# A change to a kernel

A Trainium2 kernel in raw Bass. Each change is traced through the code before it is run; then its result is given, and at the end why.

## The kernel

This version passes the check below. Parts that the changes do not touch are left out, as marked.

~~~python
from contextlib import ExitStack, contextmanager
import concourse.bass as bass
from concourse import mybir
# ... lines 4 to 9 stand in the diff
P = 128
CH = 7
GT = 14
OH = 8
WIN = 448
# ... lines 15 to 18 left out
RW = 256
HALO = 48
MAXIN = 40
DQ = 7
KEY = 8192
ASLOTS = 7
# ... lines 25 to 32 stand in the diff
    def __init__(self, eng, sem):
        self.eng, self.sem, self.n, self.steps = eng, sem, 0, 0
    def __call__(self, ins):
# ... lines 36 to 39 left out
    def loop(self, count, steps):
        base, before = self.n, self.steps
        with self.eng.Fori(0, count) as i:
            self.n = i * steps + base
            yield i
            assert self.steps - before == steps, (self.steps - before, steps)
        self.n = base + steps * count
def gnn_ffn(nc, x, src, dst, edge_weight, g_W1, g_b1, g_W2, g_b2, g_gamma, g_beta,
            gate_w, gate_b, e_W1, e_b1, e_W2, e_b2, out):
    N, D = x.shape
    E = src.shape[0]
    NX, _, H = e_W1.shape
    KC = D // P
    HC = H // P
    NT = -(-N // P)
    TAIL = N - (NT - 1) * P
    NP = NT * P
    NCH = NT // CH
    ET = -(-E // (P * 2 * GT)) * 2 * GT
    NG = ET // GT
    RB = -(-(ET + 2 * GT) // P)
    EC = RB * P
# ... lines 62 to 64 left out
    NW = NP // WIN
    FT = (2 * N + NX * (P - 1)) // P
    assert NT == NCH * CH and NP == NW * WIN and EFULL == RB - 1 and ET % (2 * OH) == 0 and KC == 2
    DT = DG * GT
    DR = DT * P // RW
# ... lines 70 to 74 left out
    RH = HALO + RW + HALO
    HW = RW // 2
    assert HW == P
    BLOCKS = [(b * STEP, (b + 1) * STEP if b < NB - 1 else DT) for b in range(NB)]
    assert all(lo < hi and lo % 2 == 0 for lo, hi in BLOCKS) and NB * STEP <= EC
    assert DR * RW == DT * P and DR <= P and UNITS % ASLOTS == 0
# ... lines 81 to 87 stand in the diff
        def sem(name):
            return ctx.enter_context(nc.semaphore(name))
# ... lines 90 to 95 stand in the diff
        src_rowf, dst_rowf = edge_row[3], edge_row[4]
        dst_lo, dst_hi, dint = edge_row[5], edge_row[6], edge_row[7].bitcast(I32)
        at = 2 * GT * D
        G = arena[:, 0:at]
        S = arena[:, at:at + 2 * GT * P]
# ... lines 101 to 121 left out
        at = 0
        def early(cols, dt=F32):
# ... lines 124 to 141 left out
        int_f = early(2 * RH)
        in_block = early(DT)
        assert at <= KC * NP
# ... lines 145 to 157 stand in the diff
        pad_a, pad_b = [a[:, 0:PAD] for a in padded]
# ... lines 159 to 174 stand in the diff
        xsT, hT, yb, ys = late(2 * D), late(2 * H), late(2 * D), late(4 * D)
        gate_i = late(FT, I32)
        assert max(at, end) <= KC * NP
        edge_cols = sb("edge_cols", 4 * EC)
        srcT = edge_cols[:, 0:EC].bitcast(I32)
        dstT, wT, dst_rel = [edge_cols[:, n * EC:(n + 1) * EC] for n in (1, 2, 3)]
# ... lines 181 to 186 left out
        gstg = sb("gstg", 2, I32)
        iota = sb("iota", WIN)
        offs = sb("offs", NW)
        dcol = sb("dcol", NW)
# ... lines 191 to 198 stand in the diff
        gw = sb("gw", KC * NX)
        b1g, b2g, gam, bet = [sb(n, D) for n in ("b1g", "b2g", "gam", "bet")]
        gb = sb("gb", NX)
        b2e = sb("b2e", NX * D)
        b1e = sb("b1e", NX * HC)
        deg, dinv, mask, rstd, nmr, sc, nb = [sb(n, NT) for n in ("deg", "dinv", "mask", "rstd", "nmr", "sc", "nb")]
        ln = sb("ln", 2 * D)
        mean_b, scale_b = sb("mean_b", D), sb("scale_b", D)
# ... lines 207 to 212 left out
        keep_row, second_exp = sb("keep_row", 1), nmean
        count_w = sb("count_w", 2 * P, BF16)
        below, every = count_w[:, 0:P], count_w[:, P:2 * P]
        cap, capx, endx = sb("cap", NX), sb("capx", NX), sb("endx", NX)
        cap_i = sb("cap_i", NX, I32)
# ... lines 218 to 223 stand in the diff
        def bank(b, cols, n=1):
            return psum[:, b:b + n, :].rearrange("p b f -> p (b f)")[:, 0:cols]
        key_p, iota_p, w_p = bank(7, RH), bank(7, RH + P)[:, RH:RH + P], bank(3, RH)
        ld_edges, ld_const, ld_exp = sem("ld_edges"), sem("ld_const"), sem("ld_exp")
        ld_x = [sem(f"ld_x{n}") for n in range(NCH)]
# ... lines 229 to 234 left out
        b1_turned = sem("b1_turned")
# ... lines 236 to 250 left out
        s_ready, summed, added, agg_done = sem("s_ready"), sem("summed"), sem("added"), sem("agg_done")
        gen_staged, gen_turn, gen_gathered = sem("gen_staged"), sem("gen_turn"), sem("gen_gathered")
        sem_gen_chain, fast_chain = sem("gen_chain"), sem("fast_chain")
        gen_s, gen_summed, gen_added = sem("gen_s"), sem("gen_summed"), sem("gen_added")
        lin_done, lin_used = sem("lin_done"), sem("lin_used")
        src_ready = sem("src_ready")
# ... lines 257 to 272 stand in the diff
        added_out = [sem(f"added_out{n}") for n in range(4)]
        xs_in = [sem(f"xs_in{n}") for n in range(XSLOTS // 2)]
# ... lines 275 to 322 left out
        SLOT_CH = [(NCH + 1) // 2, NCH // 2]
# ... lines 324 to 333 left out
        def by_eights(eng, step):
# ... lines 335 to 339 left out
            for j in range(XSLOTS * FFN_TURNS, FT):
                step(j, j % XSLOTS)
        def slot(n):
            return ring[:, n * D:(n + 1) * D]
        def turned(j):
            return bank((0, 1, 3, 4, 5, 6, 7)[j], D)
# ... lines 346 to 352 stand in the diff
        def tile3(ap, n=CH):
            return ap.rearrange("p (t d) -> p t d", t=n)
        with nc.Block() as block:
            @block.sync
            def _(sp):
# ... lines 358 to 368 left out
                for a, r in ((src, src_h), (dst, dst_h)):
                    rows = a[0:(DR + 1) * RW].rearrange("(p e) -> p e", e=RW)
                    sp.dma_start(r[0:DR, HALO:HALO + RW], rows[0:DR, :]).then_inc(ld_rows, 16)
                    sp.dma_start(r[0:DR, HALO + RW:RH], rows[1:DR + 1, 0:HALO]).then_inc(ld_rows, 16)
                    sp.dma_start(r[1:DR, 0:HALO], rows[0:DR - 1, RW - HALO:RW]).then_inc(ld_rows, 16)
                rows = edge_weight[0:DR * RW].rearrange("(p e) -> p e", e=RW)
                sp.dma_start(w_h[0:DR, HALO:HALO + RW], rows).then_inc(ld_rows, 16)
                sp.dma_start(w_h[0:DR - 1, HALO + RW:RH], rows[1:DR, 0:HALO]).then_inc(ld_rows, 16)
                def load_x():
                    for c in range(NCH):
                        if c < NCH - 1:
                            sp.dma_start(tile3(X[:, c * CH * D:(c + 1) * CH * D]), rows_of(x, c)).then_inc(ld_x[c], 16)
# ... lines 381 to 392 left out
                general = sp.value_load(flag_i[0:1, 0:1], min_val=0, max_val=1)
# ... lines 394 to 411 left out
                for c in range(NCH):
                    sp.wait_ge(y0_dve, Y_DVE * (c + 1))
                    sp.wait_ge(y0_act, (CH - Y_DVE) * (c + 1))
                    sp.dma_start(rows_of(y_tab[0], c), tile3(X[:, c * CH * D:(c + 1) * CH * D])).then_inc(y_stored[c % 2], 16)
# ... lines 416 to 418 left out
                for c in range(NCH):
                    for t, m in LAST_STORES if c == NCH - 1 else ((0, CH),):
                        t += CH * c
                        sp.wait_ge(y_ready, t + m)
                        sp.dma_start(y_tab[1][t * P:(t + m) * P, :].rearrange("(t p) d -> p t d", p=P),
                                     tile3(X[:, t * D:(t + m) * D], m)).then_inc(y_stored[c % 2], 16)
# ... lines 425 to 431 left out
                sp.dma_start(X[TAIL:P, (NT - 1) * D:NT * D], zeros[TAIL:P, :]).then_inc(ld_x[NCH - 1], 16)
                sp.wait_ge(agg_done, 2)
# ... lines 434 to 436 left out
                for c in range(NCH):
                    sp.wait_ge(lb_used, c + 1)
                    if c < NCH - 1:
                        sp.dma_start(rows_of(out, c), tile3(X[:, c * CH * D:(c + 1) * CH * D])).then_inc(total_set, 16)
                    else:
# ... lines 442 to 452 stand in the diff
                        sp.wait_ge(h_done, n - 3)
                    sp.dma_start(w1s[:, n % 4 * KC * H:(n % 4 + 1) * KC * H].rearrange("p (c h) -> p c h", c=KC),
                                 e_W1[bass.ds(e, 1), :, :].rearrange("e (c p) h -> p (e c) h", p=P)).then_inc(w1_in[n % 4], 16)
                sp.wait_ge(b1_turned, 2)
# ... lines 457 to 460 left out
                for u in range(4):
                    sp.wait_ge(added_out[u], 16 * len(range(u, FT, 4)) + 16)
            @block.gpsimd
            def _(pool):
                chain = Chain(pool, pool_chain)
                g = nc.gpsimd
# ... lines 467 to 474 stand in the diff
                g.memset(every, 1.0)
                g.memset(ones[:, :], 1.0)
                chain(g.memset(not_pad[:, :], 0.0))
                g.affine_select(out=ident[:, :], in_=ident[:, :], compare_op=ALU.not_equal, fill=1.0, base=0,
                                pattern=[[-1, P]], channel_multiplier=1)
# ... lines 480 to 483 left out
                g.iota(spare_at, [[P, DT]], base=0, channel_multiplier=1,
                       allow_small_or_imprecise_dtypes=True).then_inc(cells_at, 1)
                g.affine_select(out=not_pad[:, :], in_=not_pad[:, :], compare_op=ALU.is_gt, fill=-1.0, base=TAIL,
                                pattern=[[0, P]], channel_multiplier=-1).then_inc(consts_set, 1)
                def take_turn(sem_turn, n, at=0):
                    pool.wait_ge(sem_turn, n)
                    g.tensor_tensor(turns[:, at:at + 1], zeros[:, 0:1], zeros[:, 1:2], ALU.add).then_inc(sem_turn, 1)
# ... lines 491 to 493 left out
                general = pool.value_load(flag_i[0:1, 0:1], min_val=0, max_val=1)
# ... lines 495 to 505 left out
                for layer in range(2):
                    for n in range(2):
                        pool.wait_ge(y_stored[n], stored(n, layer))
                    with pool.If(general == 0):
                        for k in range(GG):
# ... lines 511 to 514 left out
                            for j in range(GT):
                                n, t = k % 2 * GT + j, (DG + k) * GT + j
                                pool.indirect_dma_start(
                                    G[:, n * D:(n + 1) * D], None, y_tab[layer],
                                    bass.IndirectOffsetOnAxis(srcT[:, t:t + 1], 0)).then_inc(gathered[n // 2], 16)
                    with pool.Else():
                        with pool.Fori(0, ET) as i:
                            pool.wait_ge(gen_staged, i + (ET * layer + 1))
                            take_turn(gen_turn, i + (ET * layer + 1))
                            pool.indirect_dma_start(
# ... lines 525 to 559 stand in the diff
                    u = n % XSLOTS
                    if n >= XSLOTS:
                        pool.wait_ge(f_turned, n - XSLOTS + 1)
                        pool.wait_ge(row_weights, (n - XSLOTS) * 3 + 2)
                    pool.indirect_dma_start(xs[:, u * DX:(u + 1) * DX], None, rows_x,
                                            bass.IndirectOffsetOnAxis(slot_i[:, n:n + 1], 0)).then_inc(xs_in[u // 2], 16)
# ... lines 566 to 591 left out
            def _(act):
# ... lines 593 to 620 left out
                for c in range(NCH):
                    for j in range(Y_DVE, CH):
                        t = CH * c + j
                        a.activation(X[:, t * D:(t + 1) * D], X[:, t * D:(t + 1) * D], ACT.Identity,
                                     bias=nb[:, t:t + 1], scale=sc[:, t:t + 1]).then_inc(y0_act, 1)
                def relu(i):
                    t = FINISH[0][0][i]
                    act.wait_ge(lin_used, i + 1)
                    a.activation(X[:, t * D:(t + 1) * D], tmp[:, (i % 2) * D:(i % 2 + 1) * D], ACT.Relu,
                                 scale=dinv[:, t:t + 1]).then_inc(y_ready, 1)
# ... lines 631 to 646 left out
                general = act.value_load(flag_i[0:1, 0:1], min_val=0, max_val=1)
# ... lines 648 to 665 left out
                def norm_x(c):
# ... lines 667 to 669 left out
                    for j in range(CH):
                        q = c * CH + j
                        a.activation(slot(c % 2 * CH + j), X[:, q * D:(q + 1) * D], ACT.Identity,
                                     bias=nmr[:, q:q + 1], scale=rstd[:, q:q + 1]).then_inc(ln_ready, 1)
                def copy_turned(c):
                    for j in range(CH):
                        q = c * CH + j
                        act.wait_ge(n_turned, q + 1)
                        a.activation(acc[:, :, q * P:(q + 1) * P], turned(j).rearrange("p (c n) -> p c n", c=KC),
                                     ACT.Copy).then_inc(n_copied, 1)
                act.wait_ge(agg_done, 2)
                norm_x(0)
                act.wait_ge(var_set, 3)
                a.activation(sd_b, scale_b[:, :], ACT.Sqrt).then_inc(sd_set, 1)
                norm_x(1)
                for c in range(NCH):
                    act.wait_ge(lb_used, c + 1)
# ... lines 687 to 690 left out
                    for q in range(c * CH, (c + 1) * CH):
                        if q >= 12:
                            act.wait_ge(squared, q - 11)
                        a.activation(squares[q % 12], X[:, q * D:(q + 1) * D], ACT.Square,
                                     accum_out=ssq[:, q:q + 1]).then_inc(squared, 1)
                act.wait_ge(var_set, 4)
                a.activation(rstd[:, :], rstd[:, :], ACT.Sqrt).then_inc(sd_set, 1)
                act.wait_ge(lmax_set, 1)
# ... lines 699 to 722 stand in the diff
                    if not isinstance(j, int) or j >= 1:
                        act.wait_ge(o_done, j)
                    for c in range(HC):
                        ins = a.activation(hT[:, slot * H + c * P:slot * H + (c + 1) * P],
# ... lines 727 to 734 stand in the diff
                    if not isinstance(j, int):
                        act.wait_ge(added_out[y], (j - y) * 4 + 16)
                    elif j >= 4:
# ... lines 738 to 743 stand in the diff
            @block.vector
            def _(dve):
                chain, gen_chain, chain_fast = [Chain(dve, x) for x in (dve_chain, sem_gen_chain, fast_chain)]
# ... lines 747 to 751 left out
                v.memset(X[:, (NT - 1) * D:NT * D], 0.0).then_inc(pads_set, 1)
                v.memset(zeros[:, :], 0.0).then_inc(pads_set, 1)
# ... lines 754 to 758 left out
                dve.sem_inc(gen_added, 1)
# ... lines 760 to 763 left out
                v.tensor_copy(dstT[:, :], bank(0, EC, 2)).then_inc(dstT_set, 1)
# ... lines 765 to 784 left out
                seen, first = int_f[0:DR, 0:RH], int_f[0:DR, RH:2 * RH]
# ... lines 786 to 881 left out
                general = dve.value_load(flag_i[0:1, 0:1], min_val=0, max_val=1)
# ... lines 883 to 987 left out
                def set_shift(chain):
                    t = FINISH[1][0][0]
                    rows = acc[:, :, t * P:(t + 1) * P]
# ... lines 991 to 994 left out
                    v.tensor_copy(z_sum.rearrange("p (c n) -> p c n", c=KC), rows).then_inc(z_added, 1)
                    v.tensor_copy(dscr[:, :], zeros[:, 0:1]).then_inc(shift_set, 1)
                def finish_rest(layer, first, chain):
                    for i in range(first, NT):
                        if layer == 1 and i == 1:
                            set_shift(chain)
                        finish(layer, i)
                    if layer == 0:
                        for i in range(NT - TURN_LAG, NT):
                            take_self(1, i, FINISH[0][0][i], 6)
                    else:
                        add_square(NT - 1)
                def aggregate(layer):
                    if layer == 0:
                        for n in range(SETS):
                            dve.wait_ge(self_turned, min(4 * n + 4, NT))
                            for t in range(4 * n, min(4 * n + 4, NT), 2):
                                m = min(2, NT - t)
                                v.tensor_copy(acc[:, :, t * P:(t + m) * P].rearrange("p c (t n) -> p c t n", n=P),
# ... lines 1014 to 1020 stand in the diff
                                v.tensor_scalar(S[:, n * P:(n + 1) * P], iota[:, 0:P], dst_rel[:, t:t + 1],
                                                wT[:, t:t + 1], ALU.is_equal, ALU.mult).then_inc(s_ready, 1)
                        def base_of(k):
                            return dve.value_load(base_i[0:1, k:k + 1], min_val=0, max_val=NP - P)
                        def add_block(b):
# ... lines 1026 to 1030 left out
                            v.tensor_tensor(a, a, psum[:, 6:8, 0:BW], ALU.add).then_inc(dense_added, 1)
# ... lines 1032 to 1057 left out
                            for i in FINISH[layer][1][k]:
                                finish(layer, i)
                            add_group(k)
# ... lines 1061 to 1080 stand in the diff
                chain(v.tensor_scalar(mean_b[:, :], bank(6, D), 1.0 / N, None, ALU.mult))
                chain(v.tensor_tensor(scale_b[:, :], mean_b[:, :], mean_b[:, :], ALU.mult))
                chain(v.scalar_tensor_tensor(out=scale_b[:, :], in0=bank(7, D), scalar=1.0 / N, in1=scale_b[:, :],
                                             op0=ALU.mult, op1=ALU.subtract))
                chain(v.tensor_scalar(scale_b[:, :], scale_b[:, :], 0.0, BN_EPS, ALU.max, ALU.add))
                v.tensor_copy(dscr[:, :], zeros[:, 0:1]).then_inc(var_set, 1)
                dve.wait_ge(sd_set, 3)
                chain(v.reciprocal(scale_b[:, :], sd_b))
                chain(v.tensor_tensor(scale_b[:, :], scale_b[:, :], gam[:, :], ALU.mult))
                chain(v.tensor_tensor(mean_b[:, :], mean_b[:, :], scale_b[:, :], ALU.mult))
                v.tensor_tensor(bet[:, :], bet[:, :], mean_b[:, :], ALU.subtract).then_inc(bn_set, 1)
                for c in range(NCH):
# ... lines 1093 to 1104 stand in the diff
                    xc = X[:, c * CH * D:(c + 1) * CH * D]
                    v.scalar_tensor_tensor(out=xc, in0=ring[:, n0:n0 + CH * D], scalar=0.0, in1=xc,
                                           op0=ALU.max, op1=ALU.add).then_inc(lb_used, 1)
# ... lines 1108 to 1113 left out
                def tt(o, i0, i1, op):
                    chain(v.tensor_tensor(o, i0, i1, op))
                for j in range(CH):
                    q = (NCH - 1) * CH + j
# ... lines 1118 to 1123 stand in the diff
                chain(v.tensor_copy(nmr[:, :], gated[:, :, NX]))
                tt(mask[:, :], nmr[:, :], nmr[:, :], ALU.mult)
                chain(v.scalar_tensor_tensor(out=rstd[:, :], in0=ssq[:, :], scalar=1.0 / D, in1=mask[:, :],
                                             op0=ALU.mult, op1=ALU.subtract))
                v.tensor_scalar(rstd[:, :], rstd[:, :], 0.0, LN_EPS, ALU.max, ALU.add).then_inc(var_set, 1)
# ... lines 1129 to 1141 stand in the diff
                v.tensor_scalar(by_choice[:, :, 1], red[:, :], -1.0, float(NX), ALU.mult, ALU.add)
                tt(by_tile(sel1), by_tile(sA), per_tile(red), ALU.is_equal)
                dve.wait_ge(exp_done, 1)
                chain(v.scalar_tensor_tensor(out=prob[:, :], in0=sel1[:, :], scalar=-3e38, in1=prob[:, :],
                                             op0=ALU.mult, op1=ALU.add))
                v.tensor_reduce(cw2[:, :], by_tile(prob), AX_X, ALU.max).then_inc(lmax_set, 1)
# ... lines 1148 to 1165 left out
                v.tensor_copy(dscr[:, :], zeros[:, 0:1]).then_inc(choice_set, 1)
# ... lines 1167 to 1181 left out
                v.tensor_copy(dscr[:, :], zeros[:, 0:1]).then_inc(choice_set, 1)
# ... lines 1183 to 1190 left out
                chain(v.tensor_copy(pos_i, pos[:, :]))
                chain(v.tensor_scalar(sel1[:, 0:2 * NT].bitcast(I32), pos_i, P - 1, None, ALU.bitwise_and))
                chain(v.tensor_scalar(sel2[:, 0:2 * NT].bitcast(I32), pos_i, P.bit_length() - 1, None,
                                      ALU.logical_shift_right))
                v.tensor_copy(pos_hi, sel2[:, 0:2 * NT].bitcast(I32))
                chain(v.tensor_copy(pos_lo, sel1[:, 0:2 * NT].bitcast(I32)))
                dve.wait_ge(iota7_set, 1)
                for c in range(2 * NCH):
                    if c >= HOTS:
                        dve.wait_ge(hot_used, c - HOTS + 1)
                    rows, at, node = hot_parts(c)
                    by_slot = iota7.rearrange("p (n t) -> p n t", t=CH)
                    v.tensor_tensor(at, by_slot[:, 0:FT], pos_hi[:, rows].unsqueeze(1).broadcast_to([P, FT, CH]),
                                    ALU.is_equal).then_inc(hot_at, 1)
# ... lines 1205 to 1218 stand in the diff
                chain(v.tensor_scalar(sB[:, 1:FT], sB[:, 1:FT], 16.0, None, ALU.mult))
                v.tensor_copy(gate_i[:, 1:FT], sB[:, 1:FT]).then_inc(slots_set, 1)
                def expert_of(j):
                    return dve.value_load(texp_i[0:1, bass.ds(j, 1)], min_val=0, max_val=NX - 1)
                def take_in(j, u):
                    static = isinstance(j, int)
# ... lines 1225 to 1229 left out
                    for k in range(2):
                        w = u * DX + D + 2 * k
                        v.tensor_scalar(wab[:, u % 2 * 2 + k:u % 2 * 2 + k + 1], xs[:, w + 1:w + 2], texp_f[:, bass.ds(j, 1)],
                                        xs[:, w:w + 1], ALU.is_equal, ALU.mult).then_inc(row_weights, 1)
# ... lines 1234 to 1236 left out
                    v.tensor_tensor(wcol[:, u % 4:u % 4 + 1], wab[:, u % 2 * 2:u % 2 * 2 + 1], wab[:, u % 2 * 2 + 1:u % 2 * 2 + 2], ALU.add).then_inc(row_weights, 1)
                def ffn_step(j, u):
                    static = isinstance(j, int)
# ... lines 1240 to 1245 left out
                    v.tensor_tensor(yb[:, (u % 2) * D:(u % 2 + 1) * D], bank(4 + u % 2, D),
                                    b2e[:, bass.ds(e * D, D)], ALU.add).then_inc(yb_ready, 1)
# ... lines 1248 to 1251 left out
            def _(pe):
# ... lines 1253 to 1271 left out
                general = pe.value_load(flag_i[0:1, 0:1], min_val=0, max_val=1)
# ... lines 1273 to 1301 left out
                with pe.Else():
# ... lines 1303 to 1311 left out
                    m.matmul(bank(7, NT), ident[:, :], zeros[:, 0:NT], start=False, stop=True,
                             skip_group_check=True).then_inc(deg_done, 1)
# ... lines 1314 to 1459 left out
                def turn_normed(c, j):
                    q = c * CH + j
                    if j == 0:
                        pe.wait_ge(lb_used, c + 1)
# ... lines 1464 to 1479 left out
                            gate(c * CH + j - lag)
                m.matmul(bank(3, 8), ident[:, :], zeros[:, 0:8], start=True, stop=True).then_inc(logit_done, 1)
                pe.wait_ge(member_set, 1)
                m.matmul(bank(4, T8), every, member, start=True, stop=True)
# ... lines 1484 to 1505 stand in the diff
                    ins.then_inc(f_turned, 1)
                def hidden(j, s, s4):
                    pe.wait_ge(w1_in[s4], j // 4 * 16 + 16 if isinstance(j, int) else (j - s4) * 4 + 16)
# ... lines 1509 to 1515 left out
                def output(j, s, e):
                    pe.wait_ge(h_act, j + 1)
                    for c in range(HC):
# ... lines 1519 to 1534 stand in the diff
                        pe.wait_ge(yb_ready, j - 1)
                    output(j, u % 2, e)
# ... lines 1537 to 1557 left out
~~~

## The check

Each version is built for the chip and then run in the instruction-level simulator with its race detector on. The run must end, and the outputs must be finite and agree with the reference within bounds. A version can fail by a data race, a semaphore race, a deadlock, NaN or inf, wrong values, a read of memory that it has not written, or a refusal by the build. The simulator fills memory that was never written with NaN and refuses most reads of bytes that still belong to an earlier tile. The race detector takes semaphore waits and drains, with what follows from them, as order. Queue order serves between TensorE's matmuls and transposes, except in the row-tile case below; on another engine it does not order a compute instruction's write after an earlier compute instruction's read, whatever the distance. It also counts as data races, when nothing orders them, two engines on one PSUM bank and 32-partition quadrant, reads included; two matmuls from different row tiles of one tiling mode into one bank and quadrant; and two Pool instructions in which different Q7 cores both read or both write the same 16 partitions, the cores being counted from each operand's start partition. A wait on an engine's compute instruction covers its earlier compute instructions. Most reads of SBUF or PSUM bytes last written under another tensor's name are refused, padding included.

## Change 1, to the kernel above

~~~diff
--- before.py
+++ after.py
@@ -4,6 +4,7 @@
 F32 = mybir.dt.float32
 I32 = mybir.dt.int32
 BF16 = mybir.dt.bfloat16
+F16 = mybir.dt.float16
 ALU = mybir.AluOpType
 ACT = mybir.ActivationFunctionType
 AX_X = mybir.AxisListType.X
@@ -25,8 +26,8 @@
 XSLOTS = 8
 XLEAD = 6
 SLACK = 80
-SCALED = 3
 HOTS = 3
+PART = 2
 LN_EPS = 1e-05
 BN_EPS = 1e-05
 class Chain:
@@ -81,7 +82,7 @@
     assert CELLS + DT * P < 2 ** 24 and MAXIN % 8 == 0 and MAXIN < HALO
     pairs = nc.dram_tensor("pair_weights", (CELLS + DT * P, 1), F32, kind="Internal").ap()
     y_tab = [nc.dram_tensor(f"conv{n}_rows", (NP, D), F32, kind="Internal").ap() for n in range(2)]
-    rows_x = nc.dram_tensor("rows_for_experts", (NP + P, D + 4), F32, kind="Internal").ap()
+    rows_x = nc.dram_tensor("rows_for_experts", (NP + P, D + 6), F32, kind="Internal").ap()
     with ExitStack() as ctx:
         def sb(name, cols, dt=F32):
             return ctx.enter_context(nc.sbuf_tensor(name, [P, cols], dt))
@@ -90,6 +91,7 @@
         X = sb("X", NT * D)
         ACC = sb("ACC", KC * NP)
         arena = sb("arena", NX * (KC * H + HC * D))
+        tmp = sb("tmp", 2 * D)
         acc = ACC[:, :].rearrange("p (c n) -> p c n", c=KC)
         edge_row = [arena[:, n * EC:(n + 1) * EC] for n in range(8)]
         src_row, dst_row, w_row = edge_row[0].bitcast(I32), edge_row[1].bitcast(I32), edge_row[2]
@@ -145,13 +147,14 @@
         at = 0
         def late(cols, dt=F32):
             nonlocal at
-            n = -(-cols // 2) if dt == BF16 else cols
+            n = -(-cols // 2) if dt in (BF16, F16) else cols
             at += n
             a = ACC[:, at - n:at]
             return a if dt == F32 else a.bitcast(dt)[:, 0:cols]
-        DX = D + 4
+        DX = D + 6
         T8 = NT * NX
-        XN = late(2 * CH * DX)
+        PARTS = -(-NCH // PART)
+        assert P * PART * CH <= 2 ** 11 and PARTS * FT <= 512
         PAD = 32 * NX
         prob, sel1, sel2, expd = [late(T8) for _ in range(4)]
         padded = [late(PAD + T8) for _ in range(2)]
@@ -159,16 +162,17 @@
         sA, sB = [a[:, PAD:PAD + T8] for a in padded]
         ends = [late(2 * NX) for _ in range(2)]
         member = prob[:, 0:-(-T8 // 2)].bitcast(BF16)[:, 0:T8]
-        pos, texp_f, texp_i, tile_past = late(2 * NT), late(FT), late(FT, I32), late(FT)
-        choice = late(4 * NT)
-        tile_b = late(2 * NT, BF16)
+        pos, texp_f, texp_i, tile_past = late(2 * NT), late(FT), late(FT, I32), late(FT * (NX - 1))
+        choice = late(6 * NT)
+        node_at = tmp[:, CH * P // 2:CH * P // 2 + NT].bitcast(F16)
+        by_part = padded[1][:, 0:PARTS * FT]
         pos_i = prob[:, 0:2 * NT].bitcast(I32)
         pos_lo, pos_hi = [prob[:, n * NT:(n + 1) * NT].bitcast(BF16) for n in (2, 3)]
         slot_i = prob[:, 4 * NT:4 * NT + FT].bitcast(I32)
         ffn_at = at
-        hot_lo = [late(CH * P, BF16) for _ in range(HOTS)]
-        hot_hi = [late(CH * FT, BF16) for _ in range(HOTS)]
-        hot_node = [late(CH * 2 * FT, BF16) for _ in range(HOTS)]
+        hot_lo = [late(CH * P, F16) for _ in range(HOTS)]
+        hot_hi = [late(CH * FT, F16) for _ in range(HOTS)]
+        hot_node = [late(CH * FT, F16) for _ in range(HOTS)]
         end = at
         at = ffn_at
         xs = late(XSLOTS * DX)
@@ -191,8 +195,7 @@
         ident, ones, not_pad = [sb(n, P) for n in ("ident", "ones", "not_pad")]
         zeros = sb("zeros", D)
         turns = sb("turns", 4)
-        tmp = sb("tmp", 2 * D)
-        rank8, place, spare = sb("rank8", NX), sb("place", 1), sb("spare", 1)
+        rank8, spare = sb("rank8", NX), sb("spare", 1)
         iota7 = tmp[:, 0:CH * P // 2].bitcast(BF16)
         tile_at = sb("tile_at", FT)
         W1g, W2g = sb("W1g", KC * D), sb("W2g", KC * D)
@@ -218,6 +221,7 @@
         wab, wcol = sb("wab", 4), sb("wcol", 4)
         dscr = sb("dscr", 1)
         NC = NX + 1
+        node_f = sb("node_f", 2 * NT)
         gate_mean = sb("gate_mean", KC * NC)
         squares = [G[:, 4 * KC * H + n * D:4 * KC * H + (n + 1) * D] for n in range(12)]
         psum = ctx.enter_context(nc.psum_tensor("psum", [P, 8, 512], F32))
@@ -257,16 +261,16 @@
         z_added, pads_cut = sem("z_added"), sem("pads_cut")
         sum_done, sq_ready, sq_used = sem("sum_done"), sem("sq_ready"), sem("sq_used")
         first_mean, shift_set, bn_set = sem("first_mean"), sem("shift_set"), sem("bn_set")
-        ln_ready, lb_ready, lb_used = [sem(n) for n in ("ln_ready", "lb_ready", "lb_used")]
+        ln_ready, lb_used = [sem(n) for n in ("ln_ready", "lb_used")]
         squared = sem("squared")
         n_turned, n_copied, logit_done = [sem(n) for n in ("n_turned", "n_copied", "logit_done")]
         lmax_set, exp_done = sem("lmax_set"), sem("exp_done")
         member_set, rank_done = sem("member_set"), sem("rank_done")
-        xn_ready, choice_set, choice_in = sem("xn_ready"), sem("choice_set"), sem("choice_in")
-        xn_stored = [sem(f"xn_stored{n}") for n in range(2)]
+        choice_set = sem("choice_set")
+        x_stored, choice_stored, x_normed = sem("x_stored"), sem("choice_stored"), sem("x_normed")
         total_set, iota7_set = sem("total_set"), sem("iota7_set")
         hot_ready, hot_used, slots_done = sem("hot_ready"), sem("hot_used"), sem("slots_done")
-        hot_at, hot_place, hot_tile = sem("hot_at"), sem("hot_place"), sem("hot_tile")
+        hot_at, hot_set = sem("hot_at"), sem("hot_set")
         slots_set, row_weights, yb_ready = [
             sem(n) for n in ("slots_set", "row_weights", "yb_ready")]
         may_add = sem("may_add")
@@ -346,7 +350,7 @@
         def hot_parts(c):
             rows = slice(c * CH, (c + 1) * CH)
             at = hot_hi[c % HOTS].rearrange("p (n t) -> p n t", t=CH)
-            node = hot_node[c % HOTS].rearrange("p (k n t) -> p k n t", t=CH, k=2)
+            node = hot_node[c % HOTS].rearrange("p (n t) -> p n t", t=CH)
             return rows, at, node
         def rows_of(table, c, tiles=CH):
             return table[bass.ds(c * (CH * P), tiles * P), :].rearrange("(t p) d -> p t d", p=P)
@@ -442,11 +446,10 @@
                         t0 = (NT - 1) * D
                         sp.dma_start(rows_of(out, c, CH - 1), tile3(X[:, c * CH * D:t0], CH - 1)).then_inc(total_set, 16)
                         sp.dma_start(out[(NT - 1) * P:N, :], X[0:TAIL, t0:t0 + D]).then_inc(total_set, 16)
-                for c in range(NCH):
-                    sp.wait_ge(xn_ready, CH * (c + 1))
-                    sp.wait_ge(choice_in, c + 1)
-                    r0 = (c % 2) * CH * DX
-                    sp.dma_start(rows_of(rows_x, c), tile3(XN[:, r0:r0 + CH * DX])).then_inc(xn_stored[c % 2], 16)
+                    sp.dma_start(rows_of(rows_x, c)[:, :, 0:D], tile3(X[:, c * CH * D:(c + 1) * CH * D])).then_inc(x_stored, 16)
+                sp.wait_ge(choice_set, 1)
+                sp.dma_start(rows_x[0:NP, D:DX].rearrange("(t p) k -> p t k", p=P),
+                             choice.rearrange("p (t k) -> p t k", k=6)).then_inc(choice_stored, 16)
                 def first_weights(n):
                     e = sp.value_load(texp_i[0:1, n:n + 1], min_val=0, max_val=NX - 1)
                     if n >= 4:
@@ -467,8 +470,7 @@
                 g.iota(iota[:, :], [[1, WIN]], base=0, channel_multiplier=0, allow_small_or_imprecise_dtypes=True)
                 g.iota(offs[:, :], [[-WIN, NW]], base=0, channel_multiplier=0, allow_small_or_imprecise_dtypes=True)
                 g.iota(rank8[:, :], [[-1, NX]], base=NX, channel_multiplier=0, allow_small_or_imprecise_dtypes=True)
-                g.iota(place[:, :], [[0, 1]], base=0, channel_multiplier=1, allow_small_or_imprecise_dtypes=True)
-                g.iota(spare[:, :], [[0, 1]], base=NP + P, channel_multiplier=1, allow_small_or_imprecise_dtypes=True)
+                g.iota(spare[:, :], [[0, 1]], base=NP + 1, channel_multiplier=1, allow_small_or_imprecise_dtypes=True)
                 g.iota(tile_at[:, :], [[P, FT]], base=0, channel_multiplier=0, allow_small_or_imprecise_dtypes=True)
                 g.memset(ident[:, :], 0.0)
                 g.memset(below, -1.0)
@@ -525,35 +527,25 @@
                                 G[:, 0:D], None, y_tab[layer],
                                 bass.IndirectOffsetOnAxis(gstg[:, 0:1], 0)).then_inc(gen_gathered, 16)
                 pool.wait_ge(bn_set, 1)
-                for c in range(NCH):
-                    for t in range(c * CH, c * CH + SCALED if c else 0):
-                        rows = acc[:, :, t * P:(t + 1) * P]
-                        g.tensor_tensor(rows, rows, scale_b[:, :].rearrange("p (c n) -> p c n", c=KC),
-                                        ALU.mult).then_inc(lb_ready, 1)
-                    for j in range(CH):
-                        pool.wait_ge(ln_ready, c * CH + j + 1)
-                        a = slot(c % 2 * CH + j)
-                        g.tensor_tensor(a, a, bet[:, :], ALU.add).then_inc(lb_ready, 1)
-                pool.wait_ge(logit_done, 1)
                 g.iota(iota7.rearrange("p (n t) -> p n t", t=CH), [[1, P], [0, CH]], base=0, channel_multiplier=0,
                        allow_small_or_imprecise_dtypes=True)
-                g.iota(tile_b.rearrange("p (k t) -> p k t", k=2), [[0, 2], [1, NT]], base=1, channel_multiplier=0,
-                       allow_small_or_imprecise_dtypes=True).then_inc(iota7_set, 1)
-                pool.wait_ge(choice_set, 1)
-                for c in range(NCH):
-                    if c >= 2:
-                        pool.wait_ge(xn_stored[c % 2], 16 * (c // 2))
-                    g.tensor_copy(tile3(XN[:, (c % 2) * CH * DX:(c % 2 + 1) * CH * DX])[:, :, D:DX],
-                                  choice[:, 4 * CH * c:4 * CH * (c + 1)].rearrange("p (t k) -> p t k", k=4)
-                                  ).then_inc(choice_in, 1)
+                both = node_f[:, :].rearrange("p (k t) -> p k t", k=2)
+                whole = NT // (PART * CH) * PART * CH
+                for half in range(2):
+                    g.iota(both[:, half, 0:whole].rearrange("p (s t) -> p s t", t=PART * CH),
+                           [[0, whole // (PART * CH)], [P, PART * CH]], base=1, channel_multiplier=1,
+                           allow_small_or_imprecise_dtypes=True)
+                chain(g.iota(both[:, :, whole:NT], [[0, 2], [P, NT - whole]], base=1, channel_multiplier=1,
+                             allow_small_or_imprecise_dtypes=True))
+                g.tensor_copy(node_at, node_f[:, :]).then_inc(iota7_set, 1)
                 pool.wait_ge(choice_set, 2)
-                chain(g.tensor_scalar(texp_f[:, :], tile_at[:, :], endx[:, 0:1], None, ALU.is_ge))
-                for e in range(1, NX - 1):
-                    chain(g.tensor_scalar(tile_past[:, :], tile_at[:, :], endx[:, e:e + 1], None, ALU.is_ge))
-                    chain(g.tensor_tensor(texp_f[:, :], texp_f[:, :], tile_past[:, :], ALU.add))
+                past = tile_past.rearrange("p (n e) -> p n e", e=NX - 1)
+                chain(g.tensor_tensor(past, tile_at[:, :].unsqueeze(2).broadcast_to([P, FT, NX - 1]),
+                                      endx[:, 0:NX - 1].unsqueeze(1).broadcast_to([P, FT, NX - 1]), ALU.is_ge))
+                chain(g.tensor_reduce(texp_f[:, :], past, AX_X, ALU.add))
                 g.tensor_copy(texp_i[:, :], texp_f[:, :]).then_inc(b1_turned, 1)
-                for n in range(2):
-                    pool.wait_ge(xn_stored[n], 16 * SLOT_CH[n])
+                pool.wait_ge(x_stored, 16 * NCH)
+                pool.wait_ge(choice_stored, 16)
                 pool.wait_ge(spare_zeroed, 32)
                 pool.wait_ge(total_set, 16 * (NCH + 1))
                 def gather(n):
@@ -699,24 +691,8 @@
                 a.activation(expd[:, :], prob[:, :], ACT.Exp).then_inc(exp_done, 1)
                 act.wait_ge(lmax_set, 2)
                 a.activation(second_exp[:, :], cw2[:, :], ACT.Exp).then_inc(exp_done, 1)
-                def expert_rows(c):
-                    if c >= 2:
-                        act.wait_ge(xn_stored[c % 2], 16 * (c // 2))
-                    for j in range(CH):
-                        n, t = (c % 2) * CH + j, CH * c + j
-                        a.activation(XN[:, n * DX:n * DX + D], X[:, t * D:(t + 1) * D], ACT.Identity,
-                                     bias=nmr[:, t:t + 1], scale=rstd[:, t:t + 1]).then_inc(xn_ready, 1)
-                def places(c):
-                    _, at, node = hot_parts(c)
-                    act.wait_ge(hot_at, c + 1)
-                    a.activation(node[:, 0], at, ACT.Copy,
-                                 scale=place[:, 0:1]).then_inc(hot_place, 1)
-                for c in range(NCH - 2):
-                    expert_rows(c)
-                for c in range(2 * NCH):
-                    places(c)
-                    if c in (2, 5):
-                        expert_rows(NCH - 2 + c // 3)
+                act.wait_ge(squared, NT)
+                a.activation(squares[0][:, 0:1], zeros[:, 0:1], ACT.Gelu)
                 def gelu(j, slot):
                     e = act.value_load(texp_i[0:1, bass.ds(j, 1)], min_val=0, max_val=NX - 1)
                     act.wait_ge(h_done, j + 1)
@@ -727,8 +703,19 @@
                                            psum[:, 2 + slot, c * P:(c + 1) * P], ACT.Gelu,
                                            bias=b1e[:, bass.ds(e * HC + c, 1)])
                     ins.then_inc(h_act, 1)
+                def norm_rows(n, u, turn_of_pair):
+                    if u % 2 == 0:
+                        act.wait_ge(xs_in[u // 2], turn_of_pair)
+                    row = xs[:, u * DX:(u + 1) * DX]
+                    a.activation(row[:, 0:D], row[:, 0:D], ACT.Identity, bias=row[:, D + 5:D + 6],
+                                 scale=row[:, D + 4:D + 5]).then_inc(x_normed, 1)
                 def ffn_step(j, u):
-                    if not isinstance(j, int) or j + 1 < FT:
+                    static = isinstance(j, int)
+                    if not static or j + 3 < FT:
+                        into = (u + 3) % XSLOTS
+                        norm_rows(j + 3, into, (j + 3) // XSLOTS * 32 + 16 * min(2, FT - j - 3) if static else
+                                  (j - u) * (32 // XSLOTS) + 32 * ((u + 3) // XSLOTS + 1))
+                    if not static or j + 1 < FT:
                         gelu(j + 1, (u + 1) % 2)
                     act.wait_ge(yb_ready, j + 1)
                     y = u % 4
@@ -738,6 +725,8 @@
                         act.wait_ge(added_out[y], j // 4 * 16 + 16)
                     a.activation(ys[:, y * D:(y + 1) * D], yb[:, (u % 2) * D:(u % 2 + 1) * D], ACT.Copy,
                                  scale=wcol[:, y:y + 1]).then_inc(ys_ready, 1)
+                for n in range(3):
+                    norm_rows(n, n, 32)
                 act.wait_ge(b1_turned, 2)
                 gelu(0, 0)
                 by_eights(act, ffn_step)
@@ -1014,7 +1003,21 @@
                                               bank(t // 2 % 6, m * D).rearrange("p (t c n) -> p c t n", c=KC, n=P)
                                               ).then_inc(self_added, m)
                     dve.wait_ge(self_added, NT * (layer + 1))
-                    with dve.If(general == 0):
+                    with dve.If(general == 1):
+                        with gen_chain.loop(ET, 1) as i:
+                            v.tensor_copy(gstg[:, 0:1], srcT[:, bass.ds(i, 1)]).then_inc(gen_staged, 1)
+                            gen_chain(v.tensor_scalar(dcol[:, :], offs[:, :], dstT[:, bass.ds(i, 1)], None, ALU.add))
+                            for w in range(NW):
+                                v.tensor_scalar(S[:, 0:WIN], iota[:, :], dcol[:, w:w + 1], wT[:, bass.ds(i, 1)],
+                                                ALU.is_equal, ALU.mult).then_inc(gen_s, 1)
+                                dve.wait_ge(gen_summed, i * NW + (ET * NW * layer + w + 1))
+                                dve.wait_ge(gen_added, i * NW + (ET * NW * layer + w + 1))
+                                a = acc[:, :, w * WIN:(w + 1) * WIN]
+                                v.tensor_tensor(a, a, psum[:, 0:2, 0:WIN], ALU.add).then_inc(gen_added, 1)
+                        dve.wait_ge(gen_added, 1 + ET * NW * (layer + 1))
+                        v.memset(dscr[:, :], 0.0).then_inc(agg_done, 1)
+                        finish_rest(layer, 0, gen_chain)
+                    with dve.Else():
                         def build(k):
                             for j in range(GT):
                                 n, t = k % 2 * GT + j, (DG + k) * GT + j
@@ -1061,20 +1064,6 @@
                         dve.wait_ge(added, GG * (layer + 1))
                         v.memset(dscr[:, :], 0.0).then_inc(agg_done, 1)
                         finish_rest(layer, NT - len(FINISH[layer][2]), chain_fast)
-                    with dve.Else():
-                        with gen_chain.loop(ET, 1) as i:
-                            v.tensor_copy(gstg[:, 0:1], srcT[:, bass.ds(i, 1)]).then_inc(gen_staged, 1)
-                            gen_chain(v.tensor_scalar(dcol[:, :], offs[:, :], dstT[:, bass.ds(i, 1)], None, ALU.add))
-                            for w in range(NW):
-                                v.tensor_scalar(S[:, 0:WIN], iota[:, :], dcol[:, w:w + 1], wT[:, bass.ds(i, 1)],
-                                                ALU.is_equal, ALU.mult).then_inc(gen_s, 1)
-                                dve.wait_ge(gen_summed, i * NW + (ET * NW * layer + w + 1))
-                                dve.wait_ge(gen_added, i * NW + (ET * NW * layer + w + 1))
-                                a = acc[:, :, w * WIN:(w + 1) * WIN]
-                                v.tensor_tensor(a, a, psum[:, 0:2, 0:WIN], ALU.add).then_inc(gen_added, 1)
-                        dve.wait_ge(gen_added, 1 + ET * NW * (layer + 1))
-                        v.memset(dscr[:, :], 0.0).then_inc(agg_done, 1)
-                        finish_rest(layer, 0, gen_chain)
                 aggregate(0)
                 aggregate(1)
                 dve.wait_ge(sum_done, 2)
@@ -1093,12 +1082,11 @@
                     n0 = c % 2 * CH * D
                     l3 = tile3(ring[:, n0:n0 + CH * D])
                     conv = [acc[:, k, c * CH * P:(c + 1) * CH * P].rearrange("p (t n) -> p t n", n=P) for k in range(KC)]
-                    own = SCALED if c else 0
                     for k in range(KC):
-                        ins = v.tensor_tensor(conv[k][:, own:], conv[k][:, own:], scale_b[:, k * P:(k + 1) * P].unsqueeze(1).broadcast_to(
-                            [P, CH - own, P]), ALU.mult)
-                    chain(ins)
-                    dve.wait_ge(lb_ready, CH * (c + 1) + SCALED * c)
+                        v.tensor_tensor(conv[k], conv[k], scale_b[:, k * P:(k + 1) * P].unsqueeze(1).broadcast_to([P, CH, P]), ALU.mult)
+                    dve.wait_ge(bn_set, 1)
+                    dve.wait_ge(ln_ready, CH * (c + 1))
+                    chain(v.tensor_tensor(l3, l3, bet[:, :].unsqueeze(1).broadcast_to([P, CH, D]), ALU.add))
                     for k in range(KC):
                         ins = v.tensor_tensor(l3[:, :, k * P:(k + 1) * P], l3[:, :, k * P:(k + 1) * P], conv[k], ALU.add)
                     chain(ins)
@@ -1118,6 +1106,7 @@
                     dve.wait_ge(n_turned, q + 1)
                     v.tensor_copy(acc[:, :, q * P:(q + 1) * P], turned(j).rearrange("p (c n) -> p c n", c=KC)
                                   ).then_inc(n_copied, 1)
+                by_choice = choice.rearrange("p (t k) -> p t k", k=6)
                 dve.wait_ge(squared, NT)
                 dve.wait_ge(logit_done, 1)
                 gated = bank(2, NT * NC).rearrange("p (t e) -> p t e", e=NC)
@@ -1129,13 +1118,13 @@
                 dve.wait_ge(sd_set, 4)
                 chain(v.reciprocal(mask[:, :], rstd[:, :]))
                 tt(by_tile(prob), gated[:, :, 0:NX], per_tile(mask), ALU.mult)
-                v.tensor_copy(rstd[:, :], mask[:, :])
-                v.scalar_tensor_tensor(out=nmr[:, :], in0=nmr[:, :], scalar=-1.0, in1=mask[:, :], op0=ALU.mult, op1=ALU.mult)
+                v.tensor_copy(by_choice[:, :, 4], mask[:, :])
+                v.scalar_tensor_tensor(out=by_choice[:, :, 5], in0=nmr[:, :], scalar=-1.0, in1=mask[:, :],
+                                       op0=ALU.mult, op1=ALU.mult)
                 tt(by_tile(prob), by_tile(prob), per_expert(gb), ALU.add)
                 chain(v.tensor_reduce(red[:, :], by_tile(prob), AX_X, ALU.max))
                 v.tensor_tensor(by_tile(prob), by_tile(prob), per_tile(red), ALU.subtract).then_inc(lmax_set, 1)
                 dve.wait_ge(lmax_set, 1)
-                by_choice = choice.rearrange("p (t k) -> p t k", k=4)
                 chain(v.scalar_tensor_tensor(out=by_tile(sA), in0=by_tile(prob), scalar=0.0, in1=per_expert(rank8),
                                              op0=ALU.is_equal, op1=ALU.mult))
                 chain(v.tensor_reduce(red[:, :], by_tile(sA), AX_X, ALU.max))
@@ -1205,14 +1194,21 @@
                     v.tensor_tensor(hot_lo[c % HOTS].rearrange("p (n t) -> p n t", t=CH), by_slot,
                                     pos_lo[:, rows].unsqueeze(1).broadcast_to([P, P, CH]), ALU.is_equal).then_inc(hot_ready, 1)
                     dve.wait_ge(hot_at, c + 1)
-                    v.tensor_tensor(node[:, 1], at, tile_b[:, rows].unsqueeze(1).broadcast_to([P, FT, CH]),
-                                    ALU.mult).then_inc(hot_tile, 1)
+                    v.tensor_tensor(node, at, node_at[:, rows].unsqueeze(1).broadcast_to([P, FT, CH]),
+                                    ALU.mult).then_inc(hot_set, 1)
+                part_at = wab[:, 0:PARTS]
+                chain(v.tensor_scalar(part_at, iota[:, 0:PARTS], float(P * PART * CH), None, ALU.mult))
                 dve.wait_ge(slots_done, 1)
-                node_lo, node_hi = [bank(5, 2 * FT)[:, k * FT:(k + 1) * FT] for k in range(2)]
-                v.tensor_scalar(sA[:, 0:FT], node_hi, 0.5, spare[:, 0:1], ALU.is_lt, ALU.mult)
-                chain(v.tensor_scalar(sB[:, 0:FT], node_hi, float(P), float(-P), ALU.mult, ALU.add))
-                chain(v.tensor_tensor(sA[:, 0:FT], sA[:, 0:FT], node_lo, ALU.add))
-                chain(v.tensor_tensor(sel1[:, 0:FT], sA[:, 0:FT], sB[:, 0:FT], ALU.add))
+                found, sums_of = bank(5, PARTS * FT), by_part[:, :]
+                chain(v.scalar_tensor_tensor(out=sums_of.rearrange("p (s n) -> p s n", s=PARTS),
+                                             in0=found.rearrange("p (s n) -> p s n", s=PARTS), scalar=0.5,
+                                             in1=part_at.unsqueeze(2).broadcast_to([P, PARTS, FT]),
+                                             op0=ALU.is_gt, op1=ALU.mult))
+                chain(v.tensor_tensor(sums_of, sums_of, found, ALU.add))
+                chain(v.tensor_reduce(sA[:, 0:FT], sums_of.rearrange("p (s n) -> p n s", s=PARTS), AX_X, ALU.add))
+                chain(v.tensor_scalar(sB[:, 0:FT], sA[:, 0:FT], 0.5, spare[:, 0:1], ALU.is_lt, ALU.mult))
+                chain(v.scalar_tensor_tensor(out=sel1[:, 0:FT], in0=sA[:, 0:FT], scalar=-1.0, in1=sB[:, 0:FT],
+                                             op0=ALU.add, op1=ALU.add))
                 v.tensor_copy(slot_i, sel1[:, 0:FT]).then_inc(slots_set, 1)
                 dve.wait_ge(b1_turned, 2)
                 chain(v.tensor_tensor(sB[:, 1:FT], texp_f[:, 1:FT], texp_f[:, 0:FT - 1], ALU.not_equal))
@@ -1484,22 +1480,22 @@
                 m.matmul(bank(3, T8), below, member, start=True, stop=True).then_inc(rank_done, 1)
                 for c in range(2 * NCH):
                     pe.wait_ge(hot_ready, c + 1)
-                    pe.wait_ge(hot_place, c + 1)
-                    pe.wait_ge(hot_tile, c + 1)
+                    pe.wait_ge(hot_set, c + 1)
                     lo = hot_lo[c % HOTS].rearrange("p (n t) -> p n t", t=CH)
                     _, _, node = hot_parts(c)
+                    part = c % NCH // PART
+                    first, last = c == part * PART, c == NCH + min((part + 1) * PART, NCH) - 1
                     for j in range(CH):
-                        ins = m.matmul(bank(5, 2 * FT).rearrange("p (k n) -> p k n", k=2), lo[:, :, j], node[:, :, :, j], start=(c + j == 0),
-                                       stop=(c == 2 * NCH - 1 and j == CH - 1))
+                        ins = m.matmul(bank(5, PARTS * FT)[:, part * FT:(part + 1) * FT], lo[:, :, j], node[:, :, j],
+                                       start=first and j == 0, stop=last and j == CH - 1, skip_group_check=True)
                     ins.then_inc(hot_used, 1)
                 m.matmul(bank(3, 8), ident[:, :], zeros[:, 0:8], start=True, stop=True).then_inc(slots_done, 1)
                 pe.wait_ge(b1_turned, 2)
                 pe.wait_ge(ld_exp, 16 * NX)
                 def expert_of(j):
                     return pe.value_load(texp_i[0:1, bass.ds(j, 1)], min_val=0, max_val=NX - 1)
-                def turn_x(j, u, turn_of_pair):
-                    if u % 2 == 0:
-                        pe.wait_ge(xs_in[u // 2], turn_of_pair)
+                def turn_x(j, u):
+                    pe.wait_ge(x_normed, j + 1)
                     for k in range(KC):
                         ins = m.transpose(bank(u % 2, D)[:, k * P:(k + 1) * P],
                                           xs[:, u * DX + k * P:u * DX + (k + 1) * P], ident[:, :])
@@ -1519,16 +1515,14 @@
                         ins = m.matmul(bank(4 + s, D), hT[:, s * H + c * P:s * H + (c + 1) * P],
                                        w2e[:, bass.ds(e * (HC * D) + c * D, D)], start=(c == 0), stop=(c == HC - 1))
                     ins.then_inc(o_done, 1)
-                turn_x(0, 0, 32)
-                turn_x(1, 1, 32)
+                turn_x(0, 0)
+                turn_x(1, 1)
                 hidden(0, 0, 0)
                 def ffn_step(j, u):
                     static = isinstance(j, int)
                     e = expert_of(j)
                     if not static or j + 2 < FT:
-                        into = (u + 2) % XSLOTS
-                        turn_x(j + 2, into, (j + 2) // XSLOTS * 32 + 16 * min(2, FT - j - 2) if static else
-                               (j - u) * (32 // XSLOTS) + 32 * ((u + 2) // XSLOTS + 1))
+                        turn_x(j + 2, (u + 2) % XSLOTS)
                     if not static or j + 1 < FT:
                         hidden(j + 1, (u + 1) % 2, (u + 1) % 4)
                     if not static or j >= 2:
~~~

### Trace

1. Hunks in order.
 - Adds `F16` and `PART = 2`, drops `SCALED`.
 - `rows_x` rows widen to D+6.
 - `tmp` is declared earlier.
 - The late layout in `ACC` loses `XN`. `tile_past` and `choice` grow, `node_at` (fp16) sits in `tmp`, and `by_part` is in `padded[1]`. The hot buffers become fp16 and `hot_node` halves.
 - `place` goes and `node_f` arrives.
 - Semaphores: `lb_ready`, `xn_ready`, `choice_in`, `xn_stored`, `hot_place`, `hot_tile` go. `x_stored`, `choice_stored`, `x_normed`, `hot_set` come.
 - `hot_parts` changes to 3-D.
 - sync stores raw `X`, then `choice`.
 - Pool drops its batch-norm share, builds `node_at`, and makes `texp_f` by compare and reduce.
 - ACT drops `expert_rows` and `places`, and gains a Gelu warm-up and `norm_rows`.
 - DVE swaps the If/Else arms, takes all scaling, writes statistics into `choice`, makes one product, and decodes in parts.
 - PE accumulates `PARTS` groups in bank 5 and waits on `x_normed`.

2. Sizes. N is not printed. KC=2 gives D=256. With NX=8 and H=512 assumed, the old late region fits in 2*NP columns only from about NCH=7 (old total about 12,435 of 12,544). `bank(2, NT * NC)` stops NCH at 8. NCH=7 is used below: NT=49, FT about 104, PARTS=4. The new late end is about 4208 + 5272 = 9480 columns, below 12,544. `tmp` holds 448 + 49 = 497 of 512 columns. `wab` has 4 columns for PARTS=4. `padded[1]` has 648 columns for 416. At NCH=8, `whole` equals NT and the remainder iota would be empty; the printed lines do not settle NCH.

3. Does fp16 keep node numbers exact? They are p + 128*t + 1 with t at most 13, so at most 1792. The assertion `P * PART * CH <= 2 ** 11` bounds them below fp16's first gap. Chunks 6 and 13 use t from 0 to 6 in the last part through `both[:, :, whole:NT]`. The values close.

4. May Pool write `iota7` and `node_at` in `tmp` after `bn_set` rather than after `logit_done`? The printed ACT readers of `tmp` are `relu`, issued before ACT's third `sd_set` increment. DVE waits `sd_set` 3 before raising `bn_set`, and its own `tmp` work precedes that. DVE reads `node_at` after `iota7_set` 1, raised on the Pool copy, whose input is covered by the `chain` on the last iota. Closed on printed accesses.

5. Batch norm on DVE. Both `conv[k]` products precede `chain(v.tensor_tensor(l3, ...))`, whose wait covers them. `ln_ready` reaches 7(c+1) before `l3` is read, and `bn_set` orders `bet`. The adds into `l3` follow the chain. No reader is left waiting on `lb_ready` in the printed code.

6. Store and gather of raw rows. sync waits `lb_used` c+1 before storing `X`, giving `x_stored` 16 per chunk, and Pool waits 16*NCH. `choice_set` 1 follows the DVE writes of columns 4 and 5, and `choice_stored` 16 is awaited. Node rows are thus complete. For spare rows, sA=0 gives -1 + NP+1+p = NP+p, within NP+P rows. Whether their columns D+4 and D+5 are zeroed depends on the `spare_zeroed` stores, which are left out.

7. `norm_rows` writes `xs` in place after `xs_in`. For n=0, 1, 2 the waits are 32 on pair 0 and 32 on pair 1. For j=0 it handles row 3, odd and covered by the pair. For j=5 it handles row 8, slot 0, value 64, both in the static form and in (j-u)*4 + 32*(8//8+1) = 64. PE waits `x_normed` j+1, and Pool refills after `f_turned`. No cycle appears, since gathers run ahead by `XLEAD`, six rows.

8. Gelu warm-up: `a.activation(squares[0][:, 0:1], zeros[:, 0:1], ACT.Gelu)`. ACT waited `squared` NT, so its own earlier write is ordered. `squares` lies in the arena at 4*KC*H. Whether an expert-weight load released by `squared` covers that column is in lines left out. It stays an open possible race, not a finding.

9. Hot products: `hot_at` c+1 orders `at` before the node product, and `hot_set` and `hot_ready` precede the PE reads. For c at least 3, `hot_used` c-2 protects the slot. Removing `hot_place` removes all its waits too. Closed.

10. PE groups in bank 5. The lines are `part = c % NCH // PART`, `first = c == part * PART`, and `start=first and j == 0`. With NCH=7:
 - c=0,1: part 0, start at c=0.
 - c=2,3: part 1, start at c=2.
 - c=4,5: part 2, start at c=4.
 - c=6: part 3, start at c=6.
 - c=7,8: part 0 again, no start.
 - c=9,10: part 1. c=11,12: part 2. c=13: part 3.
 All four parts are column slices of one 2 KiB bank: 0:104, 104:208, 208:312, 312:416, on the same 128 partitions. Is a start confined to its own slice?

11. The Trainium skill's PSUM page says otherwise. A `first_mm` matmul clears the written bits over the whole bank in every quadrant it writes. A later matmul without it overwrites where a bit is clear. The start at c=2 therefore clears part 0's bits. At c=4 and c=6 all earlier parts' bits are cleared again, leaving set only those of columns 312:416. The data of c=0,1 stays until c=7, j=0, which covers all 104 columns of part 0 with start=False. It overwrites the sums from the first choices, mostly with zeros. Matmuls j=1 onward then add second choices. The same happens at c=9 for part 1 and c=11 for part 2; only part 3 survives. `skip_group_check=True` silences a check and restores no bits. The old single group had one start at c+j==0, so it kept everything.

12. Consequence downstream. For slots of a first-choice assignment in nodes of parts 0 to 2, `found` is 0. Then `is_gt 0.5` gives 0, and the sum over parts is 0. `is_lt 0.5` selects the spare row NP+p. Those first-choice rows are never fed to their expert, and their contributions are missing from `out`. Indices stay in bounds, so the effect is finite if spare rows are finite.

13. Decode operands. `found` is the only PSUM input in each DVE instruction. `sB` overlaps `by_part` (columns 256:416), but it is written only after the chained reduction into `sA`. bank 5 is read after `slots_done`, raised by a later matmul. No race closes ahead of the fault.

14. Weighing. The bank-wide clear is certain on every schedule for any NCH above 2, and removes most first-choice expert contributions. The warm-up column, the spare-row statistics and an even NCH rest on unseen lines and rank below. The forecast is finite wrong values from the lost partial sums in bank 5.

Verdict before the run: it gives wrong values (chance of passing: 14 in 100).

### Result

The version was refused by the build.

~~~text
AssertionError: tensor_tensor on nc.gpsimd: is_ge with in0 dt.float32, in1 dt.float32 and out dt.float32 has no Pool-engine datapath: with a floating-point out the Pool engine runs only pow, or add, subtract and mult on floating-point inputs (neuron-cc: NCC_IBIR766 "the Pool engine only supports pow/add/subtract/mult for float TensorTensor", or NCC_IXCG966 / NCC_IXCG083 when in0 is a 32- or 64-bit integer); use nc.vector.tensor_tensor
  line 1549, in kernel: gnn_ffn(nc, *args)
  line 466, in gnn_ffn: @block.gpsimd
  line 543, in _: chain(g.tensor_tensor(past, tile_at[:, :].unsqueeze(2).broadcast_to([P, FT, NX - 1]),
~~~

## Trying a fix

The message refuses an is_ge tensor_tensor on nc.gpsimd with fp32 inputs and output; its kernel line is 543. The change set it off by merging per-expert tensor_scalar compares into `chain(g.tensor_tensor(past, ...))`. No other printed Pool tensor_tensor compares. One repair puts that compare on an engine that has it, after `tile_at` and `endx` are visible, with one `b1_turned` increment. The Vector engine keeps the single compare and reduce: `iota7_set` covers Pool's `tile_at`; the chain on `pos_lo` follows `choice_set`'s second increment, which already had to cover `endx`. Moving the reduce and copies too needs no new semaphore. The refusal also hid step 11's fault in bank 5; dropping the later parts' starts leaves their bits clear, so each overwrites once and then accumulates.

~~~diff
--- before.py
+++ after.py
@@ -540,9 +540,4 @@
                 g.tensor_copy(node_at, node_f[:, :]).then_inc(iota7_set, 1)
                 pool.wait_ge(choice_set, 2)
-                past = tile_past.rearrange("p (n e) -> p n e", e=NX - 1)
-                chain(g.tensor_tensor(past, tile_at[:, :].unsqueeze(2).broadcast_to([P, FT, NX - 1]),
-                                      endx[:, 0:NX - 1].unsqueeze(1).broadcast_to([P, FT, NX - 1]), ALU.is_ge))
-                chain(g.tensor_reduce(texp_f[:, :], past, AX_X, ALU.add))
-                g.tensor_copy(texp_i[:, :], texp_f[:, :]).then_inc(b1_turned, 1)
                 pool.wait_ge(x_stored, 16 * NCH)
                 pool.wait_ge(choice_stored, 16)
@@ -1185,4 +1180,9 @@
                 chain(v.tensor_copy(pos_lo, sel1[:, 0:2 * NT].bitcast(I32)))
                 dve.wait_ge(iota7_set, 1)
+                past = tile_past.rearrange("p (n e) -> p n e", e=NX - 1)
+                chain(v.tensor_tensor(past, tile_at[:, :].unsqueeze(2).broadcast_to([P, FT, NX - 1]),
+                                      endx[:, 0:NX - 1].unsqueeze(1).broadcast_to([P, FT, NX - 1]), ALU.is_ge))
+                chain(v.tensor_reduce(texp_f[:, :], past, AX_X, ALU.add))
+                v.tensor_copy(texp_i[:, :], texp_f[:, :]).then_inc(b1_turned, 1)
                 for c in range(2 * NCH):
                     if c >= HOTS:
@@ -1485,8 +1485,8 @@
                     _, _, node = hot_parts(c)
                     part = c % NCH // PART
-                    first, last = c == part * PART, c == NCH + min((part + 1) * PART, NCH) - 1
+                    last = c == NCH + min((part + 1) * PART, NCH) - 1
                     for j in range(CH):
                         ins = m.matmul(bank(5, PARTS * FT)[:, part * FT:(part + 1) * FT], lo[:, :, j], node[:, :, j],
-                                       start=first and j == 0, stop=last and j == CH - 1, skip_group_check=True)
+                                       start=(c + j == 0), stop=last and j == CH - 1, skip_group_check=True)
                     ins.then_inc(hot_used, 1)
                 m.matmul(bank(3, 8), ident[:, :], zeros[:, 0:8], start=True, stop=True).then_inc(slots_done, 1)
~~~

The Vector engine has the compare and the free-axis reduce, and the total of `b1_turned` stays 2. Bank 5 gets one clearing start, after which every column slice begins by overwriting. New risk lies in unprinted Pool lines that may rely on Pool having written `texp_i`. The Gelu warm-up's write to `squares[0]` against weight loads, and the spare rows' new columns, could still show. A pass is somewhat likelier than not. Chance of passing: 57 in 100.

The patched version passed the check.

The run confirms that the build accepts the compare on the Vector engine and that the whole program passes; it was not run on a chip. The patch cures the refusal. The bank 5 starts were not tested alone. "The reduce and copies" moved one copy, and "the total of `b1_turned` stays 2" rests on unprinted increments. Pool's share of this work is given up, and its `choice_set` wait is left over. Per-expert `tensor_scalar` compares on Pool were another place.

## Why change 1 failed

The rule comes from the message: on Pool, `tensor_tensor` with a floating-point output takes pow, or add, subtract and mult of floating-point inputs. Before the change, the same `is_ge` was a `tensor_scalar`, with `endx` as its per-partition scalar, and the printed Pool `tensor_tensor` calls used `ALU.add` and `ALU.mult`. Whether `g.tensor_reduce` on Pool would also have been refused was not run.

On a chip. The build refuses this version, so no program exists and nothing reaches a chip.

The trace in hindsight. After step 1 no step visited the failing call. Step 1 recorded that Pool "makes `texp_f` by compare and reduce", and the wide comparison was then taken as legal. Step 13 checked operand legality for DVE decode instructions alone. The changed instruction kind on `g` was there to see in the diff.

Steps 10 to 12 hold as reasoning from the Trainium skill's PSUM page. No run shows that fault: the build stopped first, and the patched version changes the compare and the starts together. Step 14 ranked it first, though a build refusal is met before any value. The Gelu warm-up and the spare rows that step 14 left open stand unchanged in the patched version, which passed.

Step 2's sum is slightly off. With its own NX=8, H=512 and FT=104, the new part before `xs` is 4224 columns, giving 9496 rather than 9480, and the old total is 12,447 rather than 12,435. Both still fit in 12,544.

To carry over. When a change puts a `tensor_tensor` on Pool, for instance in place of a `tensor_scalar` comparison, check the operation and the dtypes against what that instruction form accepts. Acceptance of the same ALU operation in the scalar form does not carry over.
